# A change to a kernel

A Trainium2 kernel in raw Bass. Each change is traced through the code before it is run; then its result is given, and at the end why.

## The inputs

From the reference program:

~~~python
kernel_name = 'mk_adj_preln_d2_adj_r2_b6dfd7'
~~~

The reference program's inputs, by name, type and shape:

~~~text
x: float32 [32, 256, 128]
adj: float32 [32, 256, 256]
nodemask: float32 [32, 256]
L0_gnn_weight: float32 [5, 128, 128]
L0_gnn_w_ih: float32 [384, 128]
L0_gnn_w_hh: float32 [384, 128]
L0_gnn_b_ih: float32 [384]
L0_gnn_b_hh: float32 [384]
L1_gnn_weight: float32 [128, 128]
L1_gnn_bias: float32 [128]
~~~

## The kernel

This version passes the check below. Parts that the changes do not touch are left out, as marked.

~~~python
import concourse.bass as bass
from concourse import mybir
from contextlib import ExitStack
def build(nc, x, adj, nodemask, w_msg, w_ih, w_hh, b_ih, b_hh, w_conv, b_conv, out):
    F32 = mybir.dt.float32
    F32R = mybir.dt.float32r
    ALU = mybir.AluOpType
    ACT = mybir.ActivationFunctionType
    AX = mybir.AxisListType
    B, N, D = x.shape
    L = w_msg.shape[0]
    P = 128
    K = N // P
    GB = 2
    T = GB * K
    COLS = T * P
    CH = 4
    ROUNDS = B // (GB * CH)
    STEPS = L * CH
    LAST = (L - 1) * CH
    ALL = STEPS * ROUNDS
    EPS = 1e-5
    NQ = 3
# ... lines 24 to 27 left out
    with ctx:
        def sb(name, shape, dt=F32):
            return ctx.enter_context(nc.sbuf_tensor(name, shape, dt))
        def per_chain(name, shape, dt=F32, n=CH):
            return [sb(f"{name}{i}", shape, dt) for i in range(n)]
        def bank(name):
            return ctx.enter_context(nc.psum_tensor(name, [P, COLS], F32))
        def sem(name):
            return ctx.enter_context(nc.semaphore(name))
# ... lines 37 to 43 left out
        mask_cols = small_cols[:, 0:n_mask_rows]
# ... lines 45 to 52 left out
        c_hi = sb("c_hi", [P, P], F32R)
        c_lo = sb("c_lo", [P, P], F32R)
# ... lines 55 to 61 left out
        edge = per_chain("edge", [P, T, N], F32R)
        h0 = per_chain("h0", [P, T, P])
        adj_a = per_chain("adj_a", [P, T, N], n=2)
        adj_b = per_chain("adj_b", [P, T, N])
        x2 = per_chain("x2", [P, T, P])
        h2_all = sb("h2_all", [P, 2 * COLS])
        h2 = [h2_all[:, i * COLS:(i + 1) * COLS].rearrange("p (t d) -> p t d", t=T) for i in range(2)]
        h2_hi = per_chain("h2_hi", [P, T, P], F32R)
        h2_lo = per_chain("h2_lo", [P, T, P], F32R)
        at_hi = per_chain("at_hi", [P, GB, K, N], F32R)
        at_lo = per_chain("at_lo", [P, GB, K, N], F32R)
        g_hi, g_lo = ([a[c][:, 0, :, :].rearrange("p k n -> p (k n)") for c in range(CH)] for a in (at_hi, at_lo))
# ... lines 74 to 79 left out
        p_hi = per_chain("p_hi", [P, COLS], F32R, n=2)
# ... lines 81 to 85 left out
        st1 = per_chain("st1", [P, T, 6])
        st2 = per_chain("st2", [P, T, 6])
        mv1 = per_chain("mv1", [P, 2, T])
        mv2 = per_chain("mv2", [P, 3, T])
        spare = sb("spare", [P, 1])
        inv1 = per_chain("inv1", [P, T])
        inv2 = per_chain("inv2", [P, 2 * T])
        ps_hn = [bank("ps_hn0"), bank("ps_hn1")]
        ps_r, ps_z, ps_in, ps_p, ps_t, ps_x = (bank(n) for n in ("ps_r", "ps_z", "ps_in", "ps_p", "ps_t", "ps_x"))
        in_x1 = [sem(f"in_x1_{c}") for c in range(CH)]
        in_a1 = [sem(f"in_a1_{c}") for c in range(CH)]
        in_x2 = [sem(f"in_x2_{c}") for c in range(CH)]
        in_a2 = [sem(f"in_a2_{c}") for c in range(CH)]
        stored = [sem(f"stored_{c}") for c in range(CH)]
        in_w, in_msg, in_small, in_bias = sem("in_w"), sem("in_msg"), sem("in_small"), sem("in_bias")
        t_ready, p_ready, r_ready, z_ready, gates_ready = (
            sem(n) for n in ("t_ready", "p_ready", "r_ready", "z_ready", "gates_ready"))
        hend_t, adj_t, g_ready, y_ready = (sem(n) for n in ("hend_t", "adj_t", "g_ready", "y_ready"))
        t_hi, p_split_hi, r_done, z_done, n_done = (
            sem(n) for n in ("t_hi", "p_split_hi", "r_done", "z_done", "n_done"))
        h_hi_done = sem("h_hi_done")
        n_hi_first = sem("n_hi_first")
        h2_hi_done, at_hi_done, g_hi_done, y_done = (
            sem(n) for n in ("h2_hi_done", "at_hi_done", "g_hi_done", "y_done"))
        t_lo, p_split_lo, rhn_done, cand_done, zn_done, h_done = (
            sem(n) for n in ("t_lo", "p_split_lo", "rhn_done", "cand_done", "zn_done", "h_done"))
        st1_done, mv1_done, ln1_done, h0_done, edge_done = (
            sem(n) for n in ("st1_done", "mv1_done", "ln1_done", "h0_done", "edge_done"))
        adj_summed = sem("adj_summed")
        x2_done, st2_done, mv2_done, ln2_done, h2_done, at_lo_done, g_lo_done = (
            sem(n) for n in ("x2_done", "st2_done", "mv2_done", "ln2_done", "h2_done", "at_lo_done", "g_lo_done"))
        zh_done = sem("zh_done")
        h_lo_done = sem("h_lo_done")
        h_first, n_lo_first, ve1_done, inv1_done, ve2_done, inv2_done, x3_done, h2_lo_done, out_done = (
            sem(n) for n in ("h_first", "n_lo_first", "ve1_done", "inv1_done", "ve2_done", "inv2_done",
                             "x3_done", "h2_lo_done", "out_done"))
# ... lines 122 to 124 left out
        SECOND = ([("h", c, 0) for c in range(CH)] + [("a", c, b) for c in range(CH) for b in range(GB)]
                  + [("g", 0, 0), ("g", 1, 0), ("y", 0, 0), ("g", 2, 0), ("y", 1, 0), ("g", 3, 0), ("y", 2, 0),
                     ("y", 3, 0)])
        assert len(SECOND) == STEPS
        SUM_ADJ, NORM2_STATS, NORM2, SPLIT_H2, ADD_BIAS = 0, 4, 7, 8, 11
        NORM1_STATS, NORM1, EDGES = 11, 14, 16
        class Round:
            def __init__(self, eng, r, first=None, last=None):
                self.eng, self.r = eng, r
                self.least, self.most = (r, r) if first is None else (first, last)
                self.base, self.counts, self.seen = {}, {}, {}
            def step(self, k):
                return 0 <= self.least * STEPS + k and self.most * STEPS + k < ALL
            def group(self, d):
                return 0 <= self.least + d and self.most + d < ROUNDS
            def value(self, per_round, count):
                if isinstance(self.r, int):
                    return self.r * per_round + count
                assert self.least * per_round + count > 0, (per_round, count)
                if per_round not in self.base:
                    self.base[per_round] = self.eng.snap(self.r * per_round)
                key = per_round, count
                if key not in self.counts:
                    self.counts = {key: self.eng.snap(self.base[per_round] + count)}
                return self.counts[key]
            def wait(self, s, per_round, count):
                if self.most * per_round + count > 0 and count > self.seen.get(id(s), (s, count - 1))[1]:
                    self.seen[id(s)] = s, count
                    self.eng.wait_ge(s, self.value(per_round, count))
        def rounds(eng, body):
            body(Round(eng, -1))
            body(Round(eng, 0))
            with eng.Fori(1, ROUNDS - 1) as r:
                body(Round(eng, r, 1, ROUNDS - 2))
            body(Round(eng, ROUNDS - 1))
            body(Round(eng, ROUNDS))
        block = ctx.enter_context(nc.Block())
        @block.sync
        def _(sp):
# ... lines 164 to 172 left out
            def body(q):
                r = q.r
                if q.group(+1):
                    for c in range(CH):
                        q.wait(h_first, CH, c + 1)
                        sp.dma_start(h0[c][:], x_v[(r + 1) * CH + c]).then_inc(in_x1[c], 16)
                    for c in range(2):
                        q.wait(edge_done, CH, CH + c - 1)
                        sp.dma_start(adj_a[c][:], adj_v[(r + 1) * CH + c]).then_inc(in_a1[c], 16)
                if q.least == -1:
                    sp.dma_start(w_conv_f[:], w_conv).then_inc(in_bias, 16)
                    for t in range(T):
                        sp.dma_start(b_out[:, t, :],
                                     b_conv.rearrange("(o d) -> o d", o=1).broadcast_to((P, P))).then_inc(in_bias, 16)
                if q.group(0):
                    for c in range(CH):
                        q.wait(at_lo_done, GB * CH, -GB * CH + GB * (c + 1))
                        sp.dma_start(adj_b[c][:], adj_v[r * CH + c]).then_inc(in_a2[c], 16)
                if q.group(+1):
                    for c in range(2, CH):
                        q.wait(edge_done, CH, CH + c - 1)
                        sp.dma_start(adj_a[c - 2][:], adj_v[(r + 1) * CH + c]).then_inc(in_a1[c], 16)
                for c in range(CH + 1):
                    if q.group(-1) and c < CH:
                        q.wait(out_done, CH, -CH + c + 1)
                        sp.dma_start(out_v[(r - 1) * CH + c], x2[c][:]).then_inc(stored[c], 16)
                    if q.group(0) and c > 0:
                        q.wait(stored[c - 1], 16, 0)
                        sp.dma_start(x2[c - 1][:], x_v[r * CH + c - 1]).then_inc(in_x2[c - 1], 16)
            rounds(sp, body)
            for c in range(CH):
                sp.wait_ge(stored[c], 16 * ROUNDS)
        @block.tensor
        def _(pe):
# ... lines 207 to 223 left out
            for l in range(L):
                if l >= 2:
                    pe.wait_ge(u_lo_done, l - 1)
                nc.tensor.matmul(ps_hn[l % 2][:, 0:NQ * P], w_msg_t[:, l * P:(l + 1) * P], w_ih_t,
                                 start=True, stop=True).then_inc(u_ready, 1)
            def mm3(o, w_hi, w_lo, m_hi, m_lo, start, stop):
                nc.tensor.matmul(o, w_hi, m_hi, start=start, stop=False)
                nc.tensor.matmul(o, w_hi, m_lo, start=False, stop=False)
                return nc.tensor.matmul(o, w_lo, m_hi, start=False, stop=stop)
            def gate_h(o, i, c, stop):
                w = slice(i * P, (i + 1) * P)
                return mm3(o[:], v_hi[:, w], v_lo[:, w], h_hi[c][:], h_lo[c][:], True, stop)
            def gate_m(o, i, l, k, start):
                w = slice(i * P, (i + 1) * P)
                return mm3(o[:], u_hi[:, l, w], u_lo[:, l, w], p_hi[k % 2][:], p_lo[k % 2][:], start, True)
            def hn_and_r(q, k):
                l, c = k // CH, k % CH
                if l:
                    q.wait(h_hi_done, LAST, k - CH + 1)
                    q.wait(h_lo_done, LAST, k - CH + 1)
                else:
                    q.wait(t_hi, STEPS, k + 1)
# ... lines 246 to 249 left out
                gate_h(ps_r, 0, c, False)
                q.wait(p_split_hi, STEPS, k + 1)
                q.wait(p_split_lo, STEPS, k + 1)
                gate_m(ps_r, 0, l, k, False).then_inc(r_ready, 1)
            def z_and_in(q, k):
                l, c = k // CH, k % CH
                q.wait(z_done, STEPS, k)
                gate_h(ps_z, 1, c, False)
                gate_m(ps_z, 1, l, k, False).then_inc(z_ready, 1)
                q.wait(cand_done, STEPS, k)
                gate_m(ps_in, 2, l, k, True).then_inc(gates_ready, 1)
            def aggregate(q, k):
                c = k % CH
                if k % STEPS < CH:
                    e = k // STEPS * CH + c + 1
                    q.wait(n_hi_first, CH, e)
                    q.wait(n_lo_first, CH, e)
                    q.wait(edge_done, CH, e)
                else:
                    q.wait(t_hi, STEPS, k + 1)
                    q.wait(t_lo, STEPS, k + 1)
                q.wait(p_split_hi, STEPS, k)
                q.wait(p_split_lo, STEPS, k)
                for b in range(GB):
                    for i in range(K):
# ... lines 275 to 277 left out
                        last = nc.tensor.matmul(o, n_lo[c][:, t, :], edge[c][:, t, :],
                                                start=False, stop=(i == K - 1))
                last.then_inc(p_ready, 1)
            def transposes(q, k):
                c = k % CH
                if k % STEPS < CH:
                    q.wait(h0_done, CH, k // STEPS * CH + c + 1)
                else:
                    q.wait(h_done, STEPS, k - CH + 1)
                q.wait(t_hi, STEPS, k)
                q.wait(t_lo, STEPS, k)
                for t in range(T):
                    src = h0[c][:, t, :] if k % STEPS < CH else h[c][:, t * P:(t + 1) * P]
                    last = nc.tensor.transpose(ps_t[:, t * P:(t + 1) * P], src, ident[:])
                last.then_inc(t_ready, 1)
            def bank_x_read(q, k):
                kind, c, b = SECOND[k]
                if kind == "h":
                    q.wait(x2_done, CH, -CH + c + 1)
                elif kind == "a":
                    q.wait(at_hi_done, GB * CH, -GB * CH + GB * c + b + 1)
                    q.wait(at_lo_done, GB * CH, -GB * CH + GB * c + b + 1)
                elif kind == "g":
                    q.wait(g_hi_done, CH, -CH + c + 1)
                    q.wait(g_lo_done, CH, -CH + c + 1)
                else:
                    q.wait(y_done, CH, -CH + c + 1)
            def second_conv(q, k):
                kind, c, b = SECOND[k]
                if k:
                    bank_x_read(q, k - 1)
                elif q.step(1):
                    q.wait(t_hi, STEPS, 2)
                else:
                    q.wait(y_done, CH, -CH)
                if kind == "h":
                    q.wait(h_done, STEPS, -CH + c + 1)
                    for t in range(T):
                        last = nc.tensor.transpose(ps_x[:, t * P:(t + 1) * P],
                                                   h_end[c][:, t * P:(t + 1) * P], ident[:])
                    last.then_inc(hend_t, 1)
                elif kind == "a":
                    q.wait(in_a2[c], 16, 0)
                    for i in range(K):
                        for n in range(K):
                            last = nc.tensor.transpose(
                                ps_x[:, i * N + n * P:i * N + (n + 1) * P],
                                adj_b[c][:, b * K + n, i * P:(i + 1) * P], ident[:])
                    last.then_inc(adj_t, 1)
                elif kind == "g":
                    q.wait(h2_hi_done, CH, -CH + c + 1)
                    q.wait(h2_lo_done, CH, -CH + c + 1)
                    for b in range(GB):
                        for i in range(K):
                            last = mm3(ps_x[:, b * N:(b + 1) * N],
                                       h2_hi[c][:, b * K + i, :], h2_lo[c][:, b * K + i, :],
                                       at_hi[c][:, b, i, :], at_lo[c][:, b, i, :], i == 0, i == K - 1)
                    last.then_inc(g_ready, 1)
                else:
                    q.wait(g_hi_done, CH, -CH + c + 1)
                    q.wait(g_lo_done, CH, -CH + c + 1)
                    for t in range(T):
                        w = slice(t * P, (t + 1) * P)
                        last = mm3(ps_x[:, w], g_hi[c][:, w], g_lo[c][:, w], c_hi[:], c_lo[:], True, True)
                    last.then_inc(y_ready, 1)
            pe.wait_ge(u_hi_done, L)
            pe.wait_ge(u_lo_done, L)
            pe.wait_ge(wt_act, 3)
            pe.wait_ge(wt_dve, 5)
            def body(q):
                for k in range(STEPS):
                    if q.step(k):
                        hn_and_r(q, k)
                    if q.step(k + 1):
                        aggregate(q, k + 1)
                    if q.step(k):
                        z_and_in(q, k)
                    if q.group(-1):
                        second_conv(q, k)
                    if q.step(k + 2):
                        transposes(q, k + 2)
            rounds(pe, body)
        @block.scalar
        def _(act):
            act.wait_ge(wt_ready, 1)
            nc.scalar.activation(v_hi[:], ps_z[:, 0:NQ * P], ACT.Copy).then_inc(wt_act, 1)
            act.wait_ge(wt_ready, 2)
            nc.scalar.activation(w_msg_t[:, 0:COLS], ps_in[:], ACT.Copy)
            nc.scalar.activation(w_msg_t[:, COLS:L * P], ps_p[:, 0:L * P - COLS], ACT.Copy).then_inc(wt_act, 1)
            for l in range(L):
                act.wait_ge(u_ready, l + 1)
                nc.scalar.activation(u_hi[:, l, :], ps_hn[l % 2][:, 0:NQ * P], ACT.Copy).then_inc(u_hi_done, 1)
            act.wait_ge(in_bias, 16 * (1 + T))
            nc.scalar.activation(c_hi[:], w_conv_f[:], ACT.Copy).then_inc(wt_act, 1)
            act.wait_ge(wt_dve, 4)
            def hi(dst, src):
                return nc.scalar.activation(dst, src, ACT.Copy)
            def leave_bank_x(q, k):
                kind, c, b = SECOND[k]
                if kind == "a":
                    q.wait(adj_t, GB * CH, -GB * CH + GB * c + b + 1)
                    hi(at_hi[c][:, b, :, :].rearrange("p k n -> p (k n)"), ps_x[:]).then_inc(at_hi_done, 1)
                elif kind == "g":
                    q.wait(g_ready, CH, -CH + c + 1)
                    hi(g_hi[c], ps_x[:]).then_inc(g_hi_done, 1)
                elif kind == "y":
                    q.wait(y_ready, CH, -CH + c + 1)
                    q.wait(h2_lo_done, CH, 0)
                    if c >= 2:
                        q.wait(out_done, CH, -CH + c - 1)
                    for t in range(T):
                        last = nc.scalar.activation(h2[c % 2][:, t, :], ps_x[:, t * P:(t + 1) * P], ACT.Copy,
                                                    scale=inv2[c][:, T + t:T + t + 1])
                    last.then_inc(y_done, 1)
            def body(q):
                for k in range(STEPS):
                    c_next = (k + 1) % CH
                    if q.step(k + 1):
                        q.wait(t_ready, STEPS, k + 2)
                        if (k + 1) % STEPS < CH:
                            q.wait(gates_ready, STEPS, k + 2 - CH)
                            hi(h_hi[c_next][:], ps_t[:]).then_inc(t_hi, 1)
                        else:
                            q.wait(p_ready, STEPS, k + 2 - CH)
                            hi(n_hi[c_next][:].rearrange("p t d -> p (t d)"), ps_t[:]).then_inc(t_hi, 1)
                    if q.step(k - 1):
                        q.wait(cand_done, STEPS, k)
                        nc.scalar.activation(cand[(k - 1) % 2][:], cand[(k - 1) % 2][:], ACT.Tanh,
                                             bias=b_ih_cols[:, 2:3]).then_inc(n_done, 1)
                    if q.step(k):
                        q.wait(r_ready, STEPS, k + 1)
                        q.wait(rhn_done, STEPS, k - 1)
                        nc.scalar.activation(r_g[k % 2][:], ps_r[:], ACT.Sigmoid,
                                             bias=b_rz[:, 0:1]).then_inc(r_done, 1)
                    if q.step(k - 1) and (k - 1) % STEPS < LAST:
                        q.wait(h_done, STEPS, k)
                        q.wait(gates_ready, STEPS, k)
                        hi(h_hi[(k - 1) % CH][:], h[(k - 1) % CH][:]).then_inc(h_hi_done, 1)
                    if q.step(k + 2) and (k + 2) % STEPS < CH:
                        c = (k + 2) % CH
                        q.wait(h0_done, CH, (k + 2) // STEPS * CH + c + 1)
                        q.wait(p_ready, STEPS, k + 3 - CH)
                        hi(n_hi[c][:], h0[c][:]).then_inc(n_hi_first, 1)
                    if q.step(k + 1):
                        q.wait(p_ready, STEPS, k + 2)
                        q.wait(gates_ready, STEPS, k)
                        hi(p_hi[(k + 1) % 2][:], ps_p[:]).then_inc(p_split_hi, 1)
                    if q.group(-1):
                        if 0 <= k - SPLIT_H2 < CH:
                            c = k - SPLIT_H2
                            q.wait(h2_done, CH, -CH + c + 1)
                            hi(h2_hi[c][:], h2[c % 2]).then_inc(h2_hi_done, 1)
                        if k:
                            leave_bank_x(q, k - 1)
                    if q.step(k):
                        q.wait(z_ready, STEPS, k + 1)
                        q.wait(zn_done, STEPS, k - 1)
                        q.wait(zh_done, STEPS, k - 1)
                        nc.scalar.activation(z_g[k % 2][:], ps_z[:], ACT.Sigmoid,
                                             bias=b_rz[:, 1:2]).then_inc(z_done, 1)
                if q.group(-1):
                    leave_bank_x(q, STEPS - 1)
            rounds(act, body)
        @block.vector
        def _(dve):
            dve.wait_ge(wt_ready, 1)
            nc.vector.tensor_copy(w_ih_t, ps_r[:, 0:NQ * P]).then_inc(wt_dve, 1)
            dve.wait_ge(wt_act, 1)
            nc.vector.tensor_tensor(v_lo[:], ps_z[:, 0:NQ * P], v_hi[:].bitcast(F32),
                                    ALU.subtract).then_inc(wt_dve, 1)
            dve.wait_ge(wt_ready, 3)
            nc.vector.tensor_copy(small_cols[:], ps_t[:, 0:n_mask_rows + 2 * NQ]).then_inc(wt_dve, 1)
            dve.wait_ge(wt_dve, 3)
            nc.vector.tensor_tensor(b_rz[:], b_ih_cols[:, 0:2], b_hh_cols[:, 0:2], ALU.add).then_inc(wt_dve, 1)
            for l in range(L):
                dve.wait_ge(u_hi_done, l + 1)
                nc.vector.tensor_tensor(u_lo[:, l, :], ps_hn[l % 2][:, 0:NQ * P], u_hi[:, l, :].bitcast(F32),
                                        ALU.subtract).then_inc(u_lo_done, 1)
            dve.wait_ge(wt_act, 3)
            nc.vector.tensor_tensor(c_lo[:], w_conv_f[:], c_hi[:].bitcast(F32), ALU.subtract).then_inc(wt_dve, 1)
            def lo(dst, src, part):
                return nc.vector.tensor_tensor(dst, src, part.bitcast(F32), ALU.subtract)
            def statistics(q, src, st, mv, st_done, mv_done, count):
                for t in range(T):
                    last = nc.vector.bn_stats(st[:, t, :], src[:, t, :])
                last.then_inc(st_done, 1)
                q.wait(st_done, CH, count)
                nc.vector.memset(spare[:], 0.0)
                for t in range(T):
                    last = nc.vector.bn_aggr(mv[:, 0:2, t], st[:, t, :])
                last.then_inc(mv_done, 1)
            def leave_bank_x(q, k):
                kind, c, b = SECOND[k]
                if kind == "h":
                    q.wait(hend_t, CH, -CH + c + 1)
                    q.wait(in_x2[c], 16, 0)
                    for t in range(T):
                        col = ((q.r - 1) * CH + c) * T + t
                        last = nc.vector.scalar_tensor_tensor(
                            x2[c][:, t, :], ps_x[:, t * P:(t + 1) * P], mask_cols[:, bass.ds(col, 1)],
                            x2[c][:, t, :], ALU.mult, ALU.add)
                    last.then_inc(x2_done, 1)
                elif kind == "a":
                    q.wait(at_hi_done, GB * CH, -GB * CH + GB * c + b + 1)
                    lo(at_lo[c][:, b, :, :].rearrange("p k n -> p (k n)"), ps_x[:],
                       at_hi[c][:, b, :, :].rearrange("p k n -> p (k n)")).then_inc(at_lo_done, 1)
                elif kind == "g":
                    q.wait(g_hi_done, CH, -CH + c + 1)
                    lo(g_lo[c], ps_x[:], g_hi[c]).then_inc(g_lo_done, 1)
            def before_work(q, k):
                if k:
                    leave_bank_x(q, k - 1)
                if 0 <= k - SUM_ADJ < CH:
                    c = k - SUM_ADJ
                    q.wait(in_a2[c], 16, 0)
                    nc.vector.reduce_sum(mv2[c][:, 2, :], adj_b[c][:], AX.X).then_inc(adj_summed, 1)
                if 0 <= k - NORM2_STATS < CH:
                    c = k - NORM2_STATS
                    q.wait(x2_done, CH, -CH + c + 1)
                    statistics(q, x2[c], st2[c], mv2[c], st2_done, mv2_done, -CH + c + 1)
                if 0 <= k - NORM2 < CH:
                    c = k - NORM2
                    q.wait(inv2_done, CH, -CH + c + 1)
                    if c >= 2:
                        q.wait(h2_lo_done, CH, -CH + c - 1)
                    for t in range(T):
                        last = nc.vector.tensor_scalar(h2[c % 2][:, t, :], x2[c][:, t, :], mv2[c][:, 0, t:t + 1],
                                                       inv2[c][:, t:t + 1], ALU.subtract, ALU.mult)
                    last.then_inc(ln2_done, 1)
                    q.wait(ln2_done, CH, -CH + c + 1)
                    for t in range(T):
                        last = nc.vector.tensor_scalar(h2[c % 2][:, t, :], h2[c % 2][:, t, :], 0.0,
                                                       inv2[c][:, T + t:T + t + 1], ALU.max, ALU.mult)
                    last.then_inc(h2_done, 1)
            def after_work(q, k):
                if 0 <= k - NORM1_STATS < CH:
                    c = k - NORM1_STATS
                    q.wait(in_x1[c], 16, 32)
                    statistics(q, h0[c], st1[c], mv1[c], st1_done, mv1_done, CH + c + 1)
                if 0 <= k - NORM1 < CH:
                    c = k - NORM1
                    q.wait(inv1_done, CH, CH + c + 1)
                    for t in range(T):
                        last = nc.vector.tensor_scalar(h0[c][:, t, :], h0[c][:, t, :], mv1[c][:, 0, t:t + 1],
                                                       inv1[c][:, t:t + 1], ALU.subtract, ALU.mult)
                    last.then_inc(ln1_done, 1)
                    q.wait(ln1_done, CH, CH + c + 1)
                    nc.vector.tensor_scalar(h0[c][:], h0[c][:], 0.0, None, ALU.max).then_inc(h0_done, 1)
                if 0 <= k - EDGES < CH:
                    c = k - EDGES
                    q.wait(in_a1[c], 16, 32)
                    q.wait(p_ready, STEPS, LAST + c + 1)
                    nc.vector.tensor_scalar(edge[c][:], adj_a[c % 2][:], 0.0, None,
                                            ALU.not_equal).then_inc(edge_done, 1)
            def body(q):
                for k in range(STEPS):
                    c_next, c_last = (k + 1) % CH, (k - 1) % CH
                    if q.step(k + 1):
                        q.wait(t_hi, STEPS, k + 2)
                        if (k + 1) % STEPS < CH:
                            lo(h_lo[c_next][:], ps_t[:], h_hi[c_next][:]).then_inc(t_lo, 1)
                        else:
                            lo(n_lo[c_next][:].rearrange("p t d -> p (t d)"), ps_t[:],
                               n_hi[c_next][:].rearrange("p t d -> p (t d)")).then_inc(t_lo, 1)
                    if q.step(k - 1):
                        i = (k - 1) % 2
                        q.wait(n_done, STEPS, k)
                        nc.vector.scalar_tensor_tensor(cand[i][:], z_g[i][:], 1.0, cand[i][:],
                                                       ALU.subtract, ALU.mult).then_inc(zn_done, 1)
                        q.wait(zn_done, STEPS, k)
                        q.wait(zh_done, STEPS, k)
                        dst = h[c_last] if (k - 1) % STEPS < LAST else h_end[c_last]
                        nc.vector.tensor_tensor(dst[:], zh[i][:], cand[i][:], ALU.subtract).then_inc(h_done, 1)
                    if q.step(k):
                        q.wait(r_done, STEPS, k + 1)
                        nc.vector.scalar_tensor_tensor(cand[k % 2][:], ps_hn[k % 2][:], b_hh_cols[:, 2:3],
                                                       r_g[k % 2][:], ALU.add, ALU.mult).then_inc(rhn_done, 1)
                    if q.step(k + 1):
                        q.wait(p_split_hi, STEPS, k + 2)
                        lo(p_lo[(k + 1) % 2][:], ps_p[:], p_hi[(k + 1) % 2][:]).then_inc(p_split_lo, 1)
                    if q.group(-1):
                        before_work(q, k)
                    if q.group(+1):
                        after_work(q, k)
                    if q.step(k):
                        q.wait(gates_ready, STEPS, k + 1)
                        q.wait(rhn_done, STEPS, k + 1)
                        nc.vector.tensor_tensor(cand[k % 2][:], ps_in[:], cand[k % 2][:],
                                                ALU.add).then_inc(cand_done, 1)
                if q.group(-1):
                    leave_bank_x(q, STEPS - 1)
            rounds(dve, body)
        @block.gpsimd
        def _(pool):
# ... lines 572 to 577 left out
            pool.wait_ge(const_done, 2)
            def inverse_roots(q, dst, src, added, done, count):
                nc.gpsimd.tensor_tensor(dst, src, eps[:, 0:dst.shape[1]], ALU.add).then_inc(added, 1)
                q.wait(added, CH, count)
                nc.gpsimd.tensor_tensor(dst, dst, minus_half[:, 0:dst.shape[1]], ALU.pow).then_inc(done, 1)
            def store_ready(q, k):
                kind, c, b = SECOND[k]
                if kind == "y":
                    q.wait(y_done, CH, -CH + c + 1)
                    q.wait(x3_done, CH, -CH + c + 1)
                    nc.gpsimd.tensor_tensor(x2[c][:], x2[c][:], h2[c % 2], ALU.add).then_inc(out_done, 1)
            def body(q):
                for k in range(STEPS):
                    c_next, c_last = (k + 1) % CH, (k - 1) % CH
                    if q.step(k + 1) and (k + 1) % STEPS < CH:
                        q.wait(t_lo, STEPS, k + 2)
                        nc.gpsimd.tensor_tensor(h[c_next][:], h_hi[c_next][:].bitcast(F32),
                                                h_lo[c_next][:].bitcast(F32), ALU.add).then_inc(h_first, 1)
                    if q.step(k - 1) and (k - 1) % STEPS < LAST:
                        q.wait(h_hi_done, LAST, k)
                        nc.gpsimd.tensor_tensor(h_lo[c_last][:], h[c_last][:], h_hi[c_last][:].bitcast(F32),
                                                ALU.subtract).then_inc(h_lo_done, 1)
                    if q.step(k + 2) and (k + 2) % STEPS < CH:
                        c = (k + 2) % CH
                        q.wait(n_hi_first, CH, (k + 2) // STEPS * CH + c + 1)
                        nc.gpsimd.tensor_tensor(n_lo[c][:], h0[c][:], n_hi[c][:].bitcast(F32),
                                                ALU.subtract).then_inc(n_lo_first, 1)
                    if q.group(-1):
                        if 0 <= k - NORM2_STATS < CH:
                            c = k - NORM2_STATS
                            q.wait(adj_summed, CH, -CH + c + 1)
                            q.wait(mv2_done, CH, -CH + c + 1)
                            inverse_roots(q, inv2[c][:], mv2[c][:, 1:3, :].rearrange("p s t -> p (s t)"),
                                          ve2_done, inv2_done, -CH + c + 1)
                        if 0 <= k - SPLIT_H2 < CH:
                            c = k - SPLIT_H2
                            q.wait(h2_hi_done, CH, -CH + c + 1)
                            nc.gpsimd.tensor_tensor(h2_lo[c][:], h2[c % 2], h2_hi[c][:].bitcast(F32),
                                                    ALU.subtract).then_inc(h2_lo_done, 1)
                        if 0 <= k - ADD_BIAS < CH:
                            c = k - ADD_BIAS
                            q.wait(ln2_done, CH, -CH + c + 1)
                            nc.gpsimd.tensor_tensor(x2[c][:], x2[c][:], b_out[:], ALU.add).then_inc(x3_done, 1)
                        if k:
                            store_ready(q, k - 1)
                    if q.group(+1) and 0 <= k - NORM1_STATS < CH:
                        c = k - NORM1_STATS
                        q.wait(mv1_done, CH, CH + c + 1)
                        inverse_roots(q, inv1[c][:], mv1[c][:, 1, :], ve1_done, inv1_done, CH + c + 1)
                    if q.step(k):
                        q.wait(z_done, STEPS, k + 1)
                        if k < CH:
                            q.wait(h_first, CH, k + 1)
                        nc.gpsimd.tensor_tensor(zh[k % 2][:], z_g[k % 2][:], h[k % CH][:],
                                                ALU.mult).then_inc(zh_done, 1)
                if q.group(-1):
                    store_ready(q, STEPS - 1)
            rounds(pool, body)
_INS = ["x", "adj", "nodemask", "L0_gnn_weight", "L0_gnn_w_ih", "L0_gnn_w_hh", "L0_gnn_b_ih", "L0_gnn_b_hh",
        "L1_gnn_weight", "L1_gnn_bias"]
def kernel(**inputs):
# ... lines 639 to 644 left out
    for name in _INS:
        a = _np.ascontiguousarray(inputs[name])
        arrays[f"in_{name}"] = a
        args.append(nc.dram_tensor(f"in_{name}", a.shape, _mybir.dt.from_np(a.dtype), kind="ExternalInput").ap())
    shape = inputs["x"].shape
    out = nc.dram_tensor("out", shape, _mybir.dt.from_np(_np.dtype("float32")), kind="ExternalOutput").ap()
# ... lines 651 to 653 left out
~~~

## The check

Each version is built for the chip and then run in the instruction-level simulator with its race detector on. The run must end, and the outputs must be finite and agree with the reference within bounds. A version can fail by a data race, a semaphore race, a deadlock, NaN or inf, wrong values, a read of memory that it has not written, or a refusal by the build. The simulator fills memory that was never written with NaN and refuses most reads of bytes that still belong to an earlier tile.

## Change 1, to the kernel above

~~~diff
--- before.py
+++ after.py
@@ -125,14 +125,29 @@
         SECOND = ([("h", c, 0) for c in range(CH)] + [("a", c, b) for c in range(CH) for b in range(GB)]
                   + [("g", 0, 0), ("g", 1, 0), ("y", 0, 0), ("g", 2, 0), ("y", 1, 0), ("g", 3, 0), ("y", 2, 0),
                      ("y", 3, 0)])
-        assert len(SECOND) == STEPS
-        SUM_ADJ, NORM2_STATS, NORM2, SPLIT_H2, ADD_BIAS = 0, 4, 7, 8, 11
-        NORM1_STATS, NORM1, EDGES = 11, 14, 16
+        SECOND_END = [("h", 0, 0), ("a", 0, 0), ("h", 1, 0), ("a", 0, 1), ("h", 2, 0), ("a", 1, 0), ("h", 3, 0),
+                      ("g", 0, 0), ("a", 1, 1), ("y", 0, 0), ("g", 1, 0), ("a", 2, 0), ("a", 2, 1), ("y", 1, 0),
+                      ("g", 2, 0), ("a", 3, 0), ("a", 3, 1), ("y", 2, 0), ("g", 3, 0), ("y", 3, 0)]
+        assert len(SECOND) == len(SECOND_END) == STEPS
+        IDLE_BANKS = [ps_x, ps_r, ps_z, ps_in]
+        SUM_ADJ, STATS2, NORM2, SPLIT_H2, ADD_BIAS = ([n + c for c in range(CH)] for n in (0, 4, 7, 8, 11))
+        STATS2_END, NORM2_END = [1, 3, 5, 7], [2, 4, 6, 8]
+        STATS1, NORM1, EDGES = ([n + c for c in range(CH)] for n in (11, 14, 16))
         class Round:
             def __init__(self, eng, r, first=None, last=None):
                 self.eng, self.r = eng, r
                 self.least, self.most = (r, r) if first is None else (first, last)
                 self.base, self.counts, self.seen = {}, {}, {}
+                self.end = isinstance(r, int) and r == ROUNDS
+                self.second = SECOND_END if self.end else SECOND
+                self.banks = IDLE_BANKS if self.end else [ps_x]
+                self.sum_adj = STATS2_END if self.end else SUM_ADJ
+                self.stats2 = STATS2_END if self.end else STATS2
+                self.norm2 = NORM2_END if self.end else NORM2
+                self.split_h2 = NORM2_END if self.end else SPLIT_H2
+                self.add_bias = NORM2_END if self.end else ADD_BIAS
+            def bank(self, k):
+                return self.banks[k % len(self.banks)]
             def step(self, k):
                 return 0 <= self.least * STEPS + k and self.most * STEPS + k < ALL
             def group(self, d):
@@ -291,7 +306,7 @@
                     last = nc.tensor.transpose(ps_t[:, t * P:(t + 1) * P], src, ident[:])
                 last.then_inc(t_ready, 1)
             def bank_x_read(q, k):
-                kind, c, b = SECOND[k]
+                kind, c, b = q.second[k]
                 if kind == "h":
                     q.wait(x2_done, CH, -CH + c + 1)
                 elif kind == "a":
@@ -303,17 +318,20 @@
                 else:
                     q.wait(y_done, CH, -CH + c + 1)
             def second_conv(q, k):
-                kind, c, b = SECOND[k]
-                if k:
-                    bank_x_read(q, k - 1)
+                kind, c, b = q.second[k]
+                if k >= len(q.banks):
+                    bank_x_read(q, k - len(q.banks))
+                elif q.end:
+                    q.wait(y_done, CH, -CH)
+                    q.wait(z_done, STEPS, 0)
+                    q.wait(cand_done, STEPS, 0)
                 elif q.step(1):
                     q.wait(t_hi, STEPS, 2)
-                else:
-                    q.wait(y_done, CH, -CH)
+                ps = q.bank(k)
                 if kind == "h":
                     q.wait(h_done, STEPS, -CH + c + 1)
                     for t in range(T):
-                        last = nc.tensor.transpose(ps_x[:, t * P:(t + 1) * P],
+                        last = nc.tensor.transpose(ps[:, t * P:(t + 1) * P],
                                                    h_end[c][:, t * P:(t + 1) * P], ident[:])
                     last.then_inc(hend_t, 1)
                 elif kind == "a":
@@ -321,15 +339,17 @@
                     for i in range(K):
                         for n in range(K):
                             last = nc.tensor.transpose(
-                                ps_x[:, i * N + n * P:i * N + (n + 1) * P],
+                                ps[:, i * N + n * P:i * N + (n + 1) * P],
                                 adj_b[c][:, b * K + n, i * P:(i + 1) * P], ident[:])
                     last.then_inc(adj_t, 1)
                 elif kind == "g":
                     q.wait(h2_hi_done, CH, -CH + c + 1)
                     q.wait(h2_lo_done, CH, -CH + c + 1)
+                    q.wait(at_hi_done, GB * CH, -GB * CH + GB * (c + 1))
+                    q.wait(at_lo_done, GB * CH, -GB * CH + GB * (c + 1))
                     for b in range(GB):
                         for i in range(K):
-                            last = mm3(ps_x[:, b * N:(b + 1) * N],
+                            last = mm3(ps[:, b * N:(b + 1) * N],
                                        h2_hi[c][:, b * K + i, :], h2_lo[c][:, b * K + i, :],
                                        at_hi[c][:, b, i, :], at_lo[c][:, b, i, :], i == 0, i == K - 1)
                     last.then_inc(g_ready, 1)
@@ -338,7 +358,7 @@
                     q.wait(g_lo_done, CH, -CH + c + 1)
                     for t in range(T):
                         w = slice(t * P, (t + 1) * P)
-                        last = mm3(ps_x[:, w], g_hi[c][:, w], g_lo[c][:, w], c_hi[:], c_lo[:], True, True)
+                        last = mm3(ps[:, w], g_hi[c][:, w], g_lo[c][:, w], c_hi[:], c_lo[:], True, True)
                     last.then_inc(y_ready, 1)
             pe.wait_ge(u_hi_done, L)
             pe.wait_ge(u_lo_done, L)
@@ -373,20 +393,21 @@
             def hi(dst, src):
                 return nc.scalar.activation(dst, src, ACT.Copy)
             def leave_bank_x(q, k):
-                kind, c, b = SECOND[k]
+                kind, c, b = q.second[k]
                 if kind == "a":
+                    q.wait(adj_summed, CH, -CH + c + 1)
                     q.wait(adj_t, GB * CH, -GB * CH + GB * c + b + 1)
-                    hi(at_hi[c][:, b, :, :].rearrange("p k n -> p (k n)"), ps_x[:]).then_inc(at_hi_done, 1)
+                    hi(at_hi[c][:, b, :, :].rearrange("p k n -> p (k n)"), q.bank(k)[:]).then_inc(at_hi_done, 1)
                 elif kind == "g":
                     q.wait(g_ready, CH, -CH + c + 1)
-                    hi(g_hi[c], ps_x[:]).then_inc(g_hi_done, 1)
+                    hi(g_hi[c], q.bank(k)[:]).then_inc(g_hi_done, 1)
                 elif kind == "y":
                     q.wait(y_ready, CH, -CH + c + 1)
                     q.wait(h2_lo_done, CH, 0)
                     if c >= 2:
                         q.wait(out_done, CH, -CH + c - 1)
                     for t in range(T):
-                        last = nc.scalar.activation(h2[c % 2][:, t, :], ps_x[:, t * P:(t + 1) * P], ACT.Copy,
+                        last = nc.scalar.activation(h2[c % 2][:, t, :], q.bank(k)[:, t * P:(t + 1) * P], ACT.Copy,
                                                     scale=inv2[c][:, T + t:T + t + 1])
                     last.then_inc(y_done, 1)
             def body(q):
@@ -409,6 +430,12 @@
                         q.wait(rhn_done, STEPS, k - 1)
                         nc.scalar.activation(r_g[k % 2][:], ps_r[:], ACT.Sigmoid,
                                              bias=b_rz[:, 0:1]).then_inc(r_done, 1)
+                    if q.group(-1) and k:
+                        leave_bank_x(q, k - 1)
+                    if q.step(k + 1):
+                        q.wait(p_ready, STEPS, k + 2)
+                        q.wait(gates_ready, STEPS, k)
+                        hi(p_hi[(k + 1) % 2][:], ps_p[:]).then_inc(p_split_hi, 1)
                     if q.step(k - 1) and (k - 1) % STEPS < LAST:
                         q.wait(h_done, STEPS, k)
                         q.wait(gates_ready, STEPS, k)
@@ -418,17 +445,18 @@
                         q.wait(h0_done, CH, (k + 2) // STEPS * CH + c + 1)
                         q.wait(p_ready, STEPS, k + 3 - CH)
                         hi(n_hi[c][:], h0[c][:]).then_inc(n_hi_first, 1)
-                    if q.step(k + 1):
-                        q.wait(p_ready, STEPS, k + 2)
-                        q.wait(gates_ready, STEPS, k)
-                        hi(p_hi[(k + 1) % 2][:], ps_p[:]).then_inc(p_split_hi, 1)
                     if q.group(-1):
-                        if 0 <= k - SPLIT_H2 < CH:
-                            c = k - SPLIT_H2
+                        if k in q.sum_adj:
+                            c = q.sum_adj.index(k)
+                            q.wait(in_a2[c], 16, 0)
+                            for t in range(T):
+                                last = nc.scalar.activation(at_hi[c][:, t // K, t % K, :], adj_b[c][:, t, :],
+                                                            ACT.Copy, accum_out=mv2[c][:, 2, t:t + 1])
+                            last.then_inc(adj_summed, 1)
+                        if k in q.split_h2:
+                            c = q.split_h2.index(k)
                             q.wait(h2_done, CH, -CH + c + 1)
                             hi(h2_hi[c][:], h2[c % 2]).then_inc(h2_hi_done, 1)
-                        if k:
-                            leave_bank_x(q, k - 1)
                     if q.step(k):
                         q.wait(z_ready, STEPS, k + 1)
                         q.wait(zn_done, STEPS, k - 1)
@@ -467,36 +495,30 @@
                     last = nc.vector.bn_aggr(mv[:, 0:2, t], st[:, t, :])
                 last.then_inc(mv_done, 1)
             def leave_bank_x(q, k):
-                kind, c, b = SECOND[k]
+                kind, c, b = q.second[k]
                 if kind == "h":
                     q.wait(hend_t, CH, -CH + c + 1)
                     q.wait(in_x2[c], 16, 0)
                     for t in range(T):
                         col = ((q.r - 1) * CH + c) * T + t
                         last = nc.vector.scalar_tensor_tensor(
-                            x2[c][:, t, :], ps_x[:, t * P:(t + 1) * P], mask_cols[:, bass.ds(col, 1)],
+                            x2[c][:, t, :], q.bank(k)[:, t * P:(t + 1) * P], mask_cols[:, bass.ds(col, 1)],
                             x2[c][:, t, :], ALU.mult, ALU.add)
                     last.then_inc(x2_done, 1)
                 elif kind == "a":
                     q.wait(at_hi_done, GB * CH, -GB * CH + GB * c + b + 1)
-                    lo(at_lo[c][:, b, :, :].rearrange("p k n -> p (k n)"), ps_x[:],
+                    lo(at_lo[c][:, b, :, :].rearrange("p k n -> p (k n)"), q.bank(k)[:],
                        at_hi[c][:, b, :, :].rearrange("p k n -> p (k n)")).then_inc(at_lo_done, 1)
                 elif kind == "g":
                     q.wait(g_hi_done, CH, -CH + c + 1)
-                    lo(g_lo[c], ps_x[:], g_hi[c]).then_inc(g_lo_done, 1)
+                    lo(g_lo[c], q.bank(k)[:], g_hi[c]).then_inc(g_lo_done, 1)
             def before_work(q, k):
-                if k:
-                    leave_bank_x(q, k - 1)
-                if 0 <= k - SUM_ADJ < CH:
-                    c = k - SUM_ADJ
-                    q.wait(in_a2[c], 16, 0)
-                    nc.vector.reduce_sum(mv2[c][:, 2, :], adj_b[c][:], AX.X).then_inc(adj_summed, 1)
-                if 0 <= k - NORM2_STATS < CH:
-                    c = k - NORM2_STATS
+                if k in q.stats2:
+                    c = q.stats2.index(k)
                     q.wait(x2_done, CH, -CH + c + 1)
                     statistics(q, x2[c], st2[c], mv2[c], st2_done, mv2_done, -CH + c + 1)
-                if 0 <= k - NORM2 < CH:
-                    c = k - NORM2
+                if k in q.norm2:
+                    c = q.norm2.index(k)
                     q.wait(inv2_done, CH, -CH + c + 1)
                     if c >= 2:
                         q.wait(h2_lo_done, CH, -CH + c - 1)
@@ -509,29 +531,45 @@
                         last = nc.vector.tensor_scalar(h2[c % 2][:, t, :], h2[c % 2][:, t, :], 0.0,
                                                        inv2[c][:, T + t:T + t + 1], ALU.max, ALU.mult)
                     last.then_inc(h2_done, 1)
+            def stats1(q, c, d):
+                q.wait(in_x1[c], 16, 16 * (d + 1))
+                statistics(q, h0[c], st1[c], mv1[c], st1_done, mv1_done, CH * d + c + 1)
+            def norm1(q, c, d):
+                q.wait(inv1_done, CH, CH * d + c + 1)
+                for t in range(T):
+                    last = nc.vector.tensor_scalar(h0[c][:, t, :], h0[c][:, t, :], mv1[c][:, 0, t:t + 1],
+                                                   inv1[c][:, t:t + 1], ALU.subtract, ALU.mult)
+                last.then_inc(ln1_done, 1)
+                q.wait(ln1_done, CH, CH * d + c + 1)
+                nc.vector.tensor_scalar(h0[c][:], h0[c][:], 0.0, None, ALU.max).then_inc(h0_done, 1)
+            def edges(q, c, d):
+                q.wait(in_a1[c], 16, 16 * (d + 1))
+                q.wait(p_ready, STEPS, STEPS * (d - 1) + LAST + c + 1)
+                nc.vector.tensor_scalar(edge[c][:], adj_a[c % 2][:], 0.0, None,
+                                        ALU.not_equal).then_inc(edge_done, 1)
             def after_work(q, k):
-                if 0 <= k - NORM1_STATS < CH:
-                    c = k - NORM1_STATS
-                    q.wait(in_x1[c], 16, 32)
-                    statistics(q, h0[c], st1[c], mv1[c], st1_done, mv1_done, CH + c + 1)
-                if 0 <= k - NORM1 < CH:
-                    c = k - NORM1
-                    q.wait(inv1_done, CH, CH + c + 1)
-                    for t in range(T):
-                        last = nc.vector.tensor_scalar(h0[c][:, t, :], h0[c][:, t, :], mv1[c][:, 0, t:t + 1],
-                                                       inv1[c][:, t:t + 1], ALU.subtract, ALU.mult)
-                    last.then_inc(ln1_done, 1)
-                    q.wait(ln1_done, CH, CH + c + 1)
-                    nc.vector.tensor_scalar(h0[c][:], h0[c][:], 0.0, None, ALU.max).then_inc(h0_done, 1)
-                if 0 <= k - EDGES < CH:
-                    c = k - EDGES
-                    q.wait(in_a1[c], 16, 32)
-                    q.wait(p_ready, STEPS, LAST + c + 1)
-                    nc.vector.tensor_scalar(edge[c][:], adj_a[c % 2][:], 0.0, None,
-                                            ALU.not_equal).then_inc(edge_done, 1)
+                if q.least < 0:
+                    if k == STEPS - 1:
+                        stats1(q, 0, 1), stats1(q, 1, 1), norm1(q, 0, 1), edges(q, 0, 1), norm1(q, 1, 1)
+                    return
+                if k in STATS1:
+                    stats1(q, STATS1.index(k), 1)
+                if k in NORM1:
+                    norm1(q, NORM1.index(k), 1)
+                if k in EDGES:
+                    edges(q, EDGES.index(k), 1)
+            def catch_up(q, k):
+                if k == 0:
+                    edges(q, 1, 0), stats1(q, 2, 0), norm1(q, 2, 0)
+                elif k == 1:
+                    edges(q, 2, 0), stats1(q, 3, 0), norm1(q, 3, 0)
+                elif k == 2:
+                    edges(q, 3, 0)
             def body(q):
                 for k in range(STEPS):
                     c_next, c_last = (k + 1) % CH, (k - 1) % CH
+                    if q.least < 0:
+                        after_work(q, k)
                     if q.step(k + 1):
                         q.wait(t_hi, STEPS, k + 2)
                         if (k + 1) % STEPS < CH:
@@ -552,12 +590,16 @@
                         q.wait(r_done, STEPS, k + 1)
                         nc.vector.scalar_tensor_tensor(cand[k % 2][:], ps_hn[k % 2][:], b_hh_cols[:, 2:3],
                                                        r_g[k % 2][:], ALU.add, ALU.mult).then_inc(rhn_done, 1)
+                    if q.group(-1) and k:
+                        leave_bank_x(q, k - 1)
+                    if q.most == 0:
+                        catch_up(q, k)
                     if q.step(k + 1):
                         q.wait(p_split_hi, STEPS, k + 2)
                         lo(p_lo[(k + 1) % 2][:], ps_p[:], p_hi[(k + 1) % 2][:]).then_inc(p_split_lo, 1)
                     if q.group(-1):
                         before_work(q, k)
-                    if q.group(+1):
+                    if q.group(+1) and q.least >= 0:
                         after_work(q, k)
                     if q.step(k):
                         q.wait(gates_ready, STEPS, k + 1)
@@ -580,8 +622,11 @@
                 nc.gpsimd.tensor_tensor(dst, src, eps[:, 0:dst.shape[1]], ALU.add).then_inc(added, 1)
                 q.wait(added, CH, count)
                 nc.gpsimd.tensor_tensor(dst, dst, minus_half[:, 0:dst.shape[1]], ALU.pow).then_inc(done, 1)
+            def roots1(q, c, d):
+                q.wait(mv1_done, CH, CH * d + c + 1)
+                inverse_roots(q, inv1[c][:], mv1[c][:, 1, :], ve1_done, inv1_done, CH * d + c + 1)
             def store_ready(q, k):
-                kind, c, b = SECOND[k]
+                kind, c, b = q.second[k]
                 if kind == "y":
                     q.wait(y_done, CH, -CH + c + 1)
                     q.wait(x3_done, CH, -CH + c + 1)
@@ -589,6 +634,10 @@
             def body(q):
                 for k in range(STEPS):
                     c_next, c_last = (k + 1) % CH, (k - 1) % CH
+                    if q.least < 0 and k == STEPS - 2:
+                        roots1(q, 0, 1), roots1(q, 1, 1)
+                    if q.most == 0 and k < 2:
+                        roots1(q, k + 2, 0)
                     if q.step(k + 1) and (k + 1) % STEPS < CH:
                         q.wait(t_lo, STEPS, k + 2)
                         nc.gpsimd.tensor_tensor(h[c_next][:], h_hi[c_next][:].bitcast(F32),
@@ -603,27 +652,25 @@
                         nc.gpsimd.tensor_tensor(n_lo[c][:], h0[c][:], n_hi[c][:].bitcast(F32),
                                                 ALU.subtract).then_inc(n_lo_first, 1)
                     if q.group(-1):
-                        if 0 <= k - NORM2_STATS < CH:
-                            c = k - NORM2_STATS
+                        if k in q.stats2:
+                            c = q.stats2.index(k)
                             q.wait(adj_summed, CH, -CH + c + 1)
                             q.wait(mv2_done, CH, -CH + c + 1)
                             inverse_roots(q, inv2[c][:], mv2[c][:, 1:3, :].rearrange("p s t -> p (s t)"),
                                           ve2_done, inv2_done, -CH + c + 1)
-                        if 0 <= k - SPLIT_H2 < CH:
-                            c = k - SPLIT_H2
+                        if k in q.split_h2:
+                            c = q.split_h2.index(k)
                             q.wait(h2_hi_done, CH, -CH + c + 1)
                             nc.gpsimd.tensor_tensor(h2_lo[c][:], h2[c % 2], h2_hi[c][:].bitcast(F32),
                                                     ALU.subtract).then_inc(h2_lo_done, 1)
-                        if 0 <= k - ADD_BIAS < CH:
-                            c = k - ADD_BIAS
+                        if k in q.add_bias:
+                            c = q.add_bias.index(k)
                             q.wait(ln2_done, CH, -CH + c + 1)
                             nc.gpsimd.tensor_tensor(x2[c][:], x2[c][:], b_out[:], ALU.add).then_inc(x3_done, 1)
                         if k:
                             store_ready(q, k - 1)
-                    if q.group(+1) and 0 <= k - NORM1_STATS < CH:
-                        c = k - NORM1_STATS
-                        q.wait(mv1_done, CH, CH + c + 1)
-                        inverse_roots(q, inv1[c][:], mv1[c][:, 1, :], ve1_done, inv1_done, CH + c + 1)
+                    if q.group(+1) and q.least >= 0 and k in STATS1:
+                        roots1(q, STATS1.index(k), 1)
                     if q.step(k):
                         q.wait(z_done, STEPS, k + 1)
                         if k < CH:
~~~

### Trace

1. The diff, hunk by hunk.
 - Setup: adds `SECOND_END`, `IDLE_BANKS` (ps_x, ps_r, ps_z, ps_in), schedules as lists, and per-round `q.second`, `q.banks` and the like.
 - PE `bank_x_read`/`second_conv`: rotating bank, a bank's free test at distance `len(q.banks)`, new at_hi/at_lo waits in "g".
 - ACT: `leave_bank_x` and `p_hi` move up; the adj row sum arrives, with at_hi[c] as output and mv2[c][:, 2, t] as `accum_out`.
 - DVE: loses `reduce_sum`; `leave_bank_x` moves; `after_work` splits into `stats1/norm1/edges` with offset d; `catch_up` is new.
 - Pool: `roots1` in round -1 (c=0,1) and round 0 (c=2,3), list schedules.
 - Sizes: SECOND has 4+8+8 = 20 entries, so STEPS=20, L=5, LAST=16. SECOND_END has 4 h, 8 a, 4 g and 4 y, also 20. No buffer is added.

2. Does the late start in round -1 deadlock? DVE at k=19 runs stats1(0), stats1(1), norm1(0), edges(0), norm1(1) ahead of its `t_hi` wait. With r=-1, `in_x1` is -16+32 = 16, `mv1_done` 1 and 2, and the `p_ready` count -20+17 is negative and dropped. Pool runs roots1(0), roots1(1) at k=18 before anything that needs h0, so inv1 reaches 2. PE at k=18 needs h0_done 1 for transposes(20); at k=19 aggregate(20) needs n_hi_first 1, n_lo_first 1, edge_done 1, all supplied without DVE's later work. transposes(21) needs h0_done 2 and t_lo 1. ACT at k=18 makes n_hi[0]; at k=19 the moved `p_hi` waits p_ready 1, which of ACT's work in this round needs only that n_hi. No cycle.

3. Round 0, k=0. DVE waits t_hi 2 and r_done 1; the latter needs hn_and_r(0), with p_split 1 from round -1 (partly left out, but its printed waits are met). `catch_up` then does edges(1,0), stats1(2,0), norm1(2,0). PE aggregate(1) needs edge_done 2: issued after hn_and_r(0), so r_done does not depend on it. Pool's roots1(2,0) waits mv1_done 3 and gives inv1_done 3; its preceding work (n_lo of chain 1) needs n_hi_first 2 from ACT's k=19 after p_ready 1. ACT's p_hi waits p_ready 2, after edges(1). transposes(2) needs h0_done 3, before DVE's p_split wait. k=1 repeats for chains 2 and 3; pool's k=1 roots1 needs mv1_done 4, and DVE's path there needs zh_done 1 from pool's k=0. k=2 gives edge_done 4 for aggregate(3). It flows.

4. SP in that start: adj_a[0] is reloaded for chain 2 after edge_done 1, adj_a[1] for chain 3 after edge_done 2. edges(2,0) waits in_a1[2]≥16. SP stalls in round -1 until DVE's round 0 k=0, but w_conv and the bias are issued before that stall, so the prologue is fed. The later group's second increments of in_x1 and in_a1 follow h_first or edge_done, so no wait can be met by the wrong load.

5. Sum on ACT: does the scratch write to at_hi[c] hit live data? g_hi aliases its b=0 half. The previous round's ACT ended with `leave_bank_x` of y(3), having waited y_ready for all four chains; PE's y waited g_hi_done and g_lo_done, and all g matmuls stand earlier in PE order. DVE's readers of at_hi end in at_lo_done, which PE waited for. In this round the real at_hi write waits `adj_summed`. Old values are dead and the new are not overwritten.

6. Sum against adj_b: SP reloads adj_b[c] after at_lo_done only. Formerly the sum shared DVE's queue; now at_lo waits at_hi_done and at_hi waits adj_summed, so the ACT reads finish first. mv2: column 2 is ACT's, columns 0:2 DVE's, disjoint bytes. Pool waits both adj_summed and mv2_done. Last round's pool read ended before inv2_done, then h2_done, which ACT waited for. The Trainium skill's ScalarE page gives ACTIVATE an accumulator output adding fp32 results along the free dimension, one [P,1] per t; shapes [P,N] to [P,N] match, and at_hi is a legal F32R SBUF destination.

7. Moved ACT and DVE blocks in a middle round. At ACT k, leave(k-1) needs PE second_conv(k-1), issued before hn_and_r(k). p_hi(k+1) needs aggregate(k+1), whose n_hi/n_lo come from the prior iteration or t_hi/t_lo at the iteration's head. h_hi(k-1) serves hn_and_r(k+3). Sums at k=0..3 precede leave of a(0,0) at k=5. y(0) leaves at k=15, after pool's h2_lo at k=8..11; y(2) at k=19 needs out_done 1 from pool k=15. No block.

8. End round banks. For k<4 PE waits y_done, z_done and cand_done totals. ps_z and ps_in are then read out; ps_r is covered because cand_done follows rhn_done, which follows r_done. From k=4 the read of entry k-4 is waited, in the same bank k%4. Writers and readers both use the entry index (`leave_bank_x(q, k-1)` calls `q.bank(k-1)`). The skill's rule of guarding PSUM by bank is met: at entries wait both at_hi and at_lo.

9. End round progress. k=1: leave h0, stats 0, sum 0, roots 0. k=2: at_hi(0,0), norm2 0, split 0. k=3,4 chain 1; k=5,6 chain 2 with h2_lo_done 1 from pool k=2; k=7,8 chain 3, whose h index 6 leaves at k=7. g(0) at index 7 has a(0,1) from index 3. y(0) leaves at k=10, needing all four h2_lo, finished at pool k=8. g(1) index 10 follows a(1,1) index 8; the later pairs sit likewise. `seen` drops only waits at or below an earlier count, and counts rise monotonically per kind, so none needed is lost.

10. The new g without `bank_x_read(k-1)`: explicit `at_hi_done`/`at_lo_done` at GB*(c+1) replace it. norm2 0 at k=2 overwriting h2[0]: inv2_done came from pool after its previous-round store_ready(19), so the old h2 reads precede. x2's bias add waits ln2_done, after stats and norm reads.

11. Names: SUM_ADJ etc. unpack 5 lists, STATS1 etc. 3; no printed use of the removed NORM2_STATS or NORM1_STATS remains. Fori waits with least=1 keep positive counts (adj_summed 4-4+1).

12. Forecast: no fault found. The riskiest access is ACT's scratch write into at_hi[c], closed by `q.wait(y_ready, CH, -CH + c + 1)` in the previous round and by the added `adj_summed` wait. Remaining doubt lies in omitted lines and in the accumulator output's builder rules.

Verdict before the run: it passes the check (chance of passing: 85 in 100).

### Result

The version passed the check.

## Why change 1 passed

A near version failed with a data race:

~~~text
RaceCondition: Single-core race (core 0)
WRITE(at_hi1) without proper synchronization with prior op READ(at_hi1) which is PE instruction #2914, but this WRITE is only synchronized with PE instructions through #2893.
Prior Instruction I-3409 :  PE Matmult out=[dt.float32@ps_z_set+256:[[512, 128], [1, 256]]] in=[dt.float32r@at_hi1_set+512:[[1024, 128], [1, 256]], dt.float32r@h2_lo1_set+256:[[512, 128], [1, 128]]] start_tensor_calc=False stop_tensor_calc=False tile_size=(128, 128) tile_position=(0, 0) 
[cut]
~~~

From that version to this one:

~~~diff
--- before.py
+++ after.py
@@ -346,4 +346,6 @@
                     q.wait(h2_hi_done, CH, -CH + c + 1)
                     q.wait(h2_lo_done, CH, -CH + c + 1)
+                    q.wait(at_hi_done, GB * CH, -GB * CH + GB * (c + 1))
+                    q.wait(at_lo_done, GB * CH, -GB * CH + GB * (c + 1))
                     for b in range(GB):
                         for i in range(K):
~~~

The place that could most easily have broken is the "g" matmul. With one bank, `bank_x_read(q, k - 1)` made every entry wait for its predecessor's copy-out, so at_hi and at_lo were finished before any "g". With four rotating banks in the last round, the wait reaches only entry k-4.

In `SECOND_END`, `("g", 1, 0)` is entry 10. Its bank wait concerns entry 6, `("h", 3, 0)`, while `("a", 1, 1)` is entry 8. The y entry between them waits only for entry 5's copy-out (its own bank) and chain 0's g copies, and ACT issues the hi copies of both before the one for entry 8. Nothing else tied g(1) to the b=1 half of at_hi[1]. g(2) and g(3) have the same gap; for g(0), entry 7, the bank wait covers entry 3, `("a", 0, 1)`.

The added lines `q.wait(at_hi_done, GB * CH, -GB * CH + GB * (c + 1))` and its at_lo twin close this.

The near version lacks exactly them. Its message names the read: out at ps_z+256 (entry 10 takes bank 2, ps_z; b=1) and in at at_hi1+512, the b=1 half. The unsynchronized WRITE(at_hi1) is likely ACT's copy for `("a", 1, 1)`; the message does not print that instruction. The rule, that a consumer must be ordered after its producer on another engine, comes from code and message.

On a chip. No chip run of this version is shown, and a pass in the simulator leaves that open.

The trace in hindsight. The forecast was right. Step 10 decided it: the explicit at waits "replace" the lost bank wait, and step 9's entry numbers hold on recount (g(0) 7 after a(0,1) 3, g(1) 10 after a(1,1) 8). The trace did not work out that g(1), g(2) and g(3) would be unprotected without the two lines, and it ranked the ACT scratch write into at_hi as riskier. The pass settles, for the simulator, the doubt about `accum_out` and the omitted lines. Step 3 leaned on partly left-out lines for hn_and_r and said so.

To carry over. When one PSUM bank becomes several in rotation, list which operand waits the old one-entry-back bank wait implied, and check, for each consumer in the new order, that an explicit wait or the longer bank distance still covers its last producer.
